# A change to a kernel

A Trainium2 kernel in Tile for eight cores. Each change is traced through the code before it is run; then its result is given, and at the end why.

## The inputs

From the reference program:

~~~python
kernel_name = 'mk_conv_preact_d2_conv_nhwc32_825e79'
~~~

The reference program's inputs, by name, type and shape, before any split over the cores:

~~~text
x: bfloat16 [16, 256, 32, 32]
L0_conv_pos_embedding: bfloat16 [1, 1024, 256]
L0_conv_w_qkv: bfloat16 [256, 384]
L0_conv_w_out: bfloat16 [128, 256]
L0_conv_b_out: bfloat16 [256]
L0_conv_w_ff1: bfloat16 [256, 128]
L0_conv_b_ff1: bfloat16 [128]
L0_conv_w_ff2: bfloat16 [128, 256]
L0_conv_b_ff2: bfloat16 [256]
L0_conv_g1: bfloat16 [256]
L0_conv_beta1: bfloat16 [256]
L0_conv_g2: bfloat16 [256]
L0_conv_beta2: bfloat16 [256]
L1_conv_rel_h: bfloat16 [1, 256, 1, 32]
L1_conv_rel_w: bfloat16 [1, 256, 32, 1]
L1_conv_gate_w: bfloat16 [256, 256, 3]
L1_conv_gate_b: bfloat16 [256]
L1_conv_in_proj_w: bfloat16 [1024, 256]
L1_conv_conv_w: bfloat16 [512, 1, 4]
L1_conv_conv_b: bfloat16 [512]
L1_conv_x_proj_w: bfloat16 [144, 512]
L1_conv_dt_proj_w: bfloat16 [512, 16]
L1_conv_dt_proj_b: bfloat16 [512]
L1_conv_A_log: bfloat16 [512, 64]
L1_conv_D: bfloat16 [512]
L1_conv_out_proj_w: bfloat16 [256, 512]
~~~

## The kernel

This version passes the check below. Lines that stand in the diff are not repeated here, as marked.

~~~python
import concourse.bass as bass
from concourse import mybir
from concourse.masks import make_identity
BF = mybir.dt.bfloat16
F32 = mybir.dt.float32
AL = mybir.AluOpType
# ... lines 7 to 14 stand in the diff
    v = ap.unsqueeze(dim)
    shape = list(v.shape)
    shape[dim] = n
    return v.to_broadcast(shape)
def kernel(tc, ins, outs):
    nc = tc.nc
    ts = bass.ts
    V, S, P, G, Y = nc.vector, nc.scalar, nc.tensor, nc.gpsimd, nc.sync
    def I(k):
        for p in ("", "L0_conv_", "L1_conv_"):
            if p + k in ins:
                return ins[p + k]
        raise KeyError(k)
    pers_cm = tc.sbuf_pool(name="pers", bufs=1)
    pers = pers_cm.__enter__()
    dram_cm = tc.tile_pool(name="dr", bufs=1, space=bass.MemoryType.DRAM)
# ... lines 31 to 46 stand in the diff
    wp = wp_cm.__enter__()
    def col(name, n, key=None):
        t = wp.tile([128, n], BF, name=name + "_b")
        Y.dma_start(out=t[:], in_=I(key or name)[:].rearrange("(n p) -> p n", p=128), allow_slow_non_contiguous=True)
        f = wb.tile([128, n], F32, name=name + "_f")
        G.tensor_copy(f[:], t[:])
        return f
    x_sb = wp.tile([128, 2, 2, L], BF, name="x_sb")
    xin = I("x")
    for b in range(2):
        for ct in range(2):
            Y.dma_start(out=x_sb[:, ct, b, :], in_=xin[b, ts(ct, 128)].rearrange("c h w -> c (h w)"))
    pos_sb = wp.tile([128, 8, 256], BF, name="pos_sb")
    S.dma_start(out=pos_sb[:], in_=I("pos_embedding")[0].rearrange("(k p) c -> p k c", p=128))
    wqkv = wp.tile([128, 2, 384], BF, name="wqkv")
    S.dma_start(out=wqkv[:], in_=I("w_qkv")[:, :].rearrange("(k p) e -> p k e", p=128))
    wout = wp.tile([128, 256], BF, name="wout")
    S.dma_start(out=wout[:], in_=I("w_out")[:, :])
    wff1 = wp.tile([128, 2, 128], BF, name="wff1")
    S.dma_start(out=wff1[:], in_=I("w_ff1")[:, :].rearrange("(k p) e -> p k e", p=128))
    wff2 = wp.tile([128, 256], BF, name="wff2")
    S.dma_start(out=wff2[:], in_=I("w_ff2")[:, :])
    g1, be1 = col("g1", 2), col("beta1", 2)
    g2, be2 = col("g2", 2), col("beta2", 2)
    bout, bff2 = col("b_out", 2), col("b_ff2", 2)
    bff1 = col("b_ff1", 1)
    gateb = col("gate_b", 2)
    convb = col("conv_b", 4)
    dtb = col("dt_proj_b", 4)
    Dc = col("D", 4)
    inw = wp.tile([128, 8, 256], BF, name="inw")
    S.dma_start(out=inw[:], in_=I("in_proj_w")[:, :].rearrange("(k p) c -> p k c", p=128))
    gatew = wp.tile([128, 2, 768], BF, name="gatew")
    S.dma_start(out=gatew[:], in_=I("gate_w")[:, :, :].rearrange("(k p) c t -> p k (c t)", p=128))
    convw_b = wp.tile([128, 4, 4], BF, name="convw_b")
    S.dma_start(out=convw_b[:], in_=I("conv_w")[:, 0, :].rearrange("(k p) t -> p k t", p=128))
    convw = wp.tile([128, 4, 4], F32, name="convw")
    G.tensor_copy(convw[:], convw_b[:])
    xpw = wp.tile([128, 512], BF, name="xpw")
    S.dma_start(out=xpw[:], in_=I("x_proj_w")[0:128, :])
    xpw2 = wp.tile([16, 512], BF, name="xpw2")
    S.dma_start(out=xpw2[:], in_=I("x_proj_w")[128:144, :])
    dtw = wp.tile([128, 4, 16], BF, name="dtw")
# ... lines 90 to 98 stand in the diff
    for b in range(2):
        S.dma_start(out=alog[:].rearrange("(q b) j n -> q b j n", b=2)[:, b],
                    in_=I("A_log")[:, :].rearrange("(j q) n -> q j n", j=8))
        S.dma_start(out=bint_b[:].rearrange("(q b) j -> q b j", b=2)[:, b],
                    in_=I("dt_proj_b")[:].rearrange("(j q) -> q j", j=8), allow_slow_non_contiguous=True)
    bint = wb.tile([128, 8], F32, name="bint")
    G.tensor_copy(bint[:], bint_b[:])
    eps5 = wb.tile([128, 1], F32, name="eps5")
    V.memset(eps5[:], 1e-5)
    ones_g = wb.tile([128, 128], BF, name="ones_g")
# ... lines 109 to 120 stand in the diff
    pm = pm_cm.__enter__()
    pt_cm = tc.psum_pool(name="pt", bufs=1)
    pt = pt_cm.__enter__()
    def mm(shape=(128, 512)):
        return pm.tile(list(shape), F32, name="mm", tag="mm")
    def tp():
        return pt.tile([128, 1024], BF, name="tp", tag="tp")
    posT = wp.tile([128, 2, L], BF, name="posT")
    for ct in range(2):
        t = tp()
        for k in range(8):
            P.transpose(t[:, ts(k, 128)], pos_sb[:, k, ts(ct, 128)], ident[:])
        S.copy(posT[:, ct, :], t[:])
    def center(w, g, n, name):
        wg = wp.tile([128, 2, n], BF, name=name + "_g")
        for k in range(2):
            V.tensor_scalar(out=wg[:, k, :], in0=w[:, k, :], scalar1=g[:, k:k + 1], scalar2=None, op0=AL.mult)
        m = mm()
        for k in range(2):
            P.matmul(m[:, :n], lhsT=ones_c[:], rhs=wg[:, k, :], start=k == 0, stop=k == 1)
        wc = wp.tile([128, 2, n], BF, name=name + "_c")
        for k in range(2):
            V.tensor_tensor(out=wc[:, k, :], in0=wg[:, k, :], in1=m[:, :n], op=AL.subtract)
        return wc
    def bias_of(w, be, lo, extra, name):
        beb = wp.tile([128, 2], BF, name=name + "_bb")
        V.tensor_copy(beb[:], be[:])
        m = mm()
        for k in range(2):
            P.matmul(m[:, 0:1], lhsT=w[:, k, lo:lo + 128], rhs=beb[:, k:k + 1], start=k == 0, stop=k == 1)
        t = wp.tile([128, 1], F32, name=name)
        if extra is None:
            V.tensor_copy(t[:], m[:, 0:1])
        else:
            V.tensor_tensor(out=t[:], in0=m[:, 0:1], in1=extra[:, 0:1], op=AL.add)
        return t
    wqkv_c = center(wqkv, g1, 384, "wqkv")
    qb0 = bias_of(wqkv, be1, 0, None, "qb0")
    kb = bias_of(wqkv, be1, 128, None, "kb")
    vb = bias_of(wqkv, be1, 256, None, "vb")
    qscale = 32 ** -0.5
    qb = wp.tile([128, 1], F32, name="qb")
# ... lines 163 to 168 stand in the diff
            S.activation(sq[:, ct], src[:, ct], AF.Square)
        st = wp.tile([128, 2, 2, 2, 16], F32, name="gn_st", tag="gn_st")
        for b in range(2):
            for q in range(2):
                for s, z in enumerate((src, sq)):
                    m = mm()
                    for ct in range(2):
                        P.matmul(m[:], lhsT=ones_g[:], rhs=z[:, ct, b, ts(q, 512)], start=ct == 0, stop=ct == 1)
                    V.tensor_reduce(out=st[:, s, b, q, :], in_=m[:].rearrange("p (h g w) -> p g h w", g=16, w=2),
                                    axis=AX.XY, op=AL.add)
        me = wp.tile([128, 2, 2, 16], F32, name="gn_me", tag="gn_me")
        V.tensor_tensor(out=me[:], in0=st[:, :, :, 0, :], in1=st[:, :, :, 1, :], op=AL.add)
        var = wp.tile([128, 2, 16], F32, name="gn_var", tag="gn_var")
        V.tensor_tensor(out=var[:], in0=me[:, 0], in1=me[:, 0], op=AL.mult)
        V.tensor_tensor(out=var[:], in0=me[:, 1], in1=var[:], op=AL.subtract)
        V.tensor_scalar(out=var[:], in0=var[:], scalar1=0.0, scalar2=None, op0=AL.max)
        S.activation(var[:], var[:], AF.Ln, bias=eps5[:])
        S.activation(var[:], var[:], AF.Exp, scale=-0.5)
        sc = wp.tile([128, 2, 16, 2], BF, name=name + "_sc")
        sh = wp.tile([128, 2, 16, 2], BF, name=name + "_sh")
        nm = wp.tile([128, 2, 16], F32, name="gn_nm", tag="gn_nm")
        V.scalar_tensor_tensor(out=nm[:], in0=me[:, 0], scalar=-1.0, in1=var[:], op0=AL.mult, op1=AL.mult)
        V.tensor_copy(sc[:], _rep(var[:], 3, 2))
        V.tensor_copy(sh[:], _rep(nm[:], 3, 2))
        return (sc[:].rearrange("p b g w -> p b (g w)"), sh[:].rearrange("p b g w -> p b (g w)"))
    sc1, sh1 = group_norm_coefs(x_sb, "gn1", wp)
    tok = wp.tile([128, 2, 2, L], BF, name="tok")
    def hw(ap):
        return ap.rearrange("p (h w) -> p h w", w=32)
    for b in range(2):
        for ct in range(2):
            d = tok[:, ct, b, :]
            V.tensor_tensor(out=hw(d), in0=hw(x_sb[:, ct, b, :]), in1=_rep(sc1[:, b], 1, 32), op=AL.mult)
            V.tensor_tensor(out=d, in0=d, in1=posT[:, ct, :], op=AL.add)
            V.tensor_tensor(out=hw(d), in0=hw(d), in1=_rep(sh1[:, b], 1, 32), op=AL.add)
    def ln_scaled(src, name):
        dst = wp.tile([128, 2, 2, L], BF, name="ln_out", tag="b8")
        for b in range(2):
            for q in range(2):
                sl = ts(q, 512)
                sq = wp.tile([128, 2, 512], BF, name="ln_sq", tag="ln_sq", bufs=2)
                S.activation(sq[:], src[:, :, b, sl], AF.Square)
                mean, e2 = mm(), mm()
                for ct in range(2):
                    P.matmul(mean[:], lhsT=ones_c[:], rhs=src[:, ct, b, sl], start=ct == 0, stop=ct == 1)
                for ct in range(2):
                    P.matmul(e2[:], lhsT=ones_c[:], rhs=sq[:, ct, :], start=ct == 0, stop=ct == 1)
                m2 = wp.tile([128, 512], F32, name="ln_m2", tag="ln_m2", bufs=2)
                S.activation(m2[:], mean[:], AF.Square)
                V.tensor_tensor(out=m2[:], in0=e2[:], in1=m2[:], op=AL.subtract)
                V.tensor_scalar(out=m2[:], in0=m2[:], scalar1=0.0, scalar2=None, op0=AL.max)
                S.activation(m2[:], m2[:], AF.Ln, bias=eps5[:])
                rs = wp.tile([128, 512], BF, name="ln_rs", tag="ln_rs", bufs=2)
                S.activation(rs[:], m2[:], AF.Exp, scale=-0.5)
                V.tensor_tensor(out=dst[:, :, b, sl], in0=src[:, :, b, sl], in1=_rep(rs[:], 1, 2), op=AL.mult)
        return dst
    tn = ln_scaled(tok, "ln1")
    qT = wp.tile([128, 2, L], BF, name="qT")
    kT = wp.tile([128, 2, L], BF, name="kT")
    vv = wp.tile([128, 2, 8, 128], BF, name="vv")
    for b in range(2):
        for q in range(2):
            sl = ts(q, 512)
            m = mm()
            for ct in range(2):
                P.matmul(m[:], lhsT=wqkv_c[:, ct, 0:128], rhs=tn[:, ct, b, sl], start=ct == 0, stop=ct == 1)
            S.activation(qT[:, b, sl], m[:], AF.Identity, bias=qb[:], scale=qscale)
            m = mm()
            for ct in range(2):
                P.matmul(m[:], lhsT=wqkv_c[:, ct, 128:256], rhs=tn[:, ct, b, sl], start=ct == 0, stop=ct == 1)
            S.activation(kT[:, b, sl], m[:], AF.Identity, bias=kb[:])
            m = mm()
            for k in range(4):
                for ct in range(2):
                    P.matmul(m[:, ts(k, 128)], lhsT=tn[:, ct, b, q * 512 + k * 128:q * 512 + k * 128 + 128],
                             rhs=wqkv_c[:, ct, 256:384], start=ct == 0, stop=ct == 1)
            V.tensor_copy(vv[:, b, 4 * q:4 * q + 4, :], m[:].rearrange("p (k e) -> p k e", k=4))
    pt_cm.__exit__(None, None, None)
    ps_cm = tc.psum_pool(name="ps", bufs=2)
    ps = ps_cm.__enter__()
    pp_cm = tc.psum_pool(name="pp", bufs=1)
    pp = pp_cm.__enter__()
    oT = wp.tile([128, 2, L], BF, name="oT")
    it = 0
    for b in range(2):
        for qt in range(8):
            o_sb = wp.tile([128, 128], BF, name="o_sb", tag="o_sb", bufs=2)
            rsum = wp.tile([128, 4], F32, name="rsum", tag="rsum", bufs=2)
            O = pm.tile([128, 4, 32], F32, name="O", tag="mm")
            for h in range(4):
                hs = slice(32 * h, 32 * h + 32)
                sc = ps.tile([128, L], F32, name="sc", tag="sc")
                for q in range(2):
                    P.matmul(sc[:, ts(q, 512)], lhsT=qT[hs, b, ts(qt, 128)], rhs=kT[hs, b, ts(q, 512)], start=True, stop=True)
                nmx = wp.tile([128, 1], F32, name="nmx", tag="nmx", bufs=4)
                V.tensor_reduce(out=nmx[:], in_=sc[:], axis=AX.X, op=AL.max, negate=True)
                pr = wp.tile([128, L], BF, name="pr", tag="pr", bufs=3)
                S.activation(pr[:], sc[:], AF.Exp, bias=nmx[:], accum_out=rsum[:, h:h + 1])
                t = pp.tile([128, 8, 128], BF, name="ptp", tag="ptp")
                for k in range(8):
                    P.transpose(t[:, k, :], pr[:, ts(k, 128)], ident[:])
                prT = wp.tile([128, 8, 128], BF, name="prT", tag="prT", bufs=3)
                if it % 2 == 0:
                    S.copy(prT[:], t[:])
                else:
                    V.tensor_copy(prT[:], t[:])
                it += 1
                for k in range(8):
                    P.matmul(O[:, h, :], lhsT=prT[:, k, :], rhs=vv[:, b, k, hs], start=k == 0, stop=k == 7)
            rinv = wp.tile([128, 4], F32, name="rinv", tag="rinv", bufs=2)
            V.reciprocal(rinv[:], rsum[:])
            V.tensor_tensor(out=o_sb[:].rearrange("p (h e) -> p h e", h=4), in0=O[:], in1=_rep(rinv[:], 2, 32), op=AL.mult)
            t = pp.tile([128, 128], BF, name="otp", tag="otp")
            P.transpose(t[:], o_sb[:], ident[:])
            V.tensor_scalar(out=oT[:, b, ts(qt, 128)], in0=t[:], scalar1=vb[:], scalar2=None, op0=AL.add)
    pp_cm.__exit__(None, None, None)
    ps_cm.__exit__(None, None, None)
    pt_cm = tc.psum_pool(name="pt2", bufs=2)
    pt = pt_cm.__enter__()
    tok2 = wp.tile([128, 2, 2, L], BF, name="tok2")
    for b in range(2):
        for q in range(2):
            for ct in range(2):
                m = mm()
                P.matmul(m[:], lhsT=wout[:, ts(ct, 128)], rhs=oT[:, b, ts(q, 512)], start=True, stop=True)
                V.scalar_tensor_tensor(out=tok2[:, ct, b, ts(q, 512)], in0=m[:], scalar=bout[:, ct:ct + 1],
                                       in1=tok[:, ct, b, ts(q, 512)], op0=AL.add, op1=AL.add)
    tn2 = ln_scaled(tok2, "ln2")
    for b in range(2):
        for q in range(2):
            sl = ts(q, 512)
            m = mm()
            for ct in range(2):
                P.matmul(m[:], lhsT=wff1_c[:, ct, :], rhs=tn2[:, ct, b, sl], start=ct == 0, stop=ct == 1)
            hd = wp.tile([128, 512], BF, name="hd", tag="hd", bufs=2)
            S.activation(hd[:], m[:], AF.Gelu, bias=fb[:])
            for ct in range(2):
                m = mm()
                P.matmul(m[:], lhsT=wff2[:, ts(ct, 128)], rhs=hd[:], start=True, stop=True)
                tt = wp.tile([128, 512], F32, name="tt", tag="tt", bufs=2)
# ... lines 309 to 551 stand in the diff
~~~

## The check

Each version is built for the chip and then run in the instruction-level simulator with its race detector on. The run must end, and the outputs must be finite and agree with the reference within bounds. A version can fail by a data race, a semaphore race, a deadlock, NaN or inf, wrong values, a read of memory that it has not written, or a refusal by the build. The simulator fills memory that was never written with NaN and refuses most reads of bytes that still belong to an earlier tile. Tile gives a tile its slot at its first write; tiles of one tag take their slots in the order in which the code first writes them, while other ready work may be reordered; a deadlock over slots is found when the kernel is built. The race detector takes semaphore waits and drains, with what follows from them, as order. Queue order serves between TensorE's matmuls and transposes, except in the row-tile case below; on another engine it does not order a compute instruction's write after an earlier compute instruction's read, whatever the distance. It also counts as data races, when nothing orders them, two engines on one PSUM bank and 32-partition quadrant, reads included; two matmuls from different row tiles of one tiling mode into one bank and quadrant; and two Pool instructions in which different Q7 cores both read or both write the same 16 partitions, the cores being counted from each operand's start partition. A wait on an engine's compute instruction covers its earlier compute instructions. Most reads of SBUF or PSUM bytes last written under another tensor's name are refused, padding included.

## Change 1, to the kernel above

~~~diff
--- before.py
+++ after.py
@@ -7,8 +7,10 @@
 AF = mybir.ActivationFunctionType
 AX = mybir.AxisListType
 T = 32
+TB = 128
 L = 1024
-NCH = L // T
+CHUNKS = [(0, 8), (8, 8), (16, 16)] + [(t, T) for t in range(32, L, T)]
+PIECES = [(0, 256), (256, 256), (512, 256), (768, 192), (960, 64)]
 def input_shard_spec():
     return {"x": (("core_a", "core_b", "hbm"), None, None, None)}
 def _rep(ap, dim, n):
@@ -31,16 +33,14 @@
     dram = dram_cm.__enter__()
     ident = pers.tile([128, 128], BF, name="ident")
     make_identity(nc, ident[:])
-    dint = pers.tile([128, 8, L], BF, name="dint")
     Bt = pers.tile([128, L], F32, name="Bt")
     Cz = pers.tile([128, L, 2], BF, name="Cz")
     WoT = pers.tile([128, 4, 256], BF, name="WoT")
     diagD = pers.tile([128, 4, 128], BF, name="diagD")
-    ctx = pers.tile([128, 2, 2, L], BF, name="ctx")
     x1 = pers.tile([128, 2, 2, L], BF, name="x1")
-    xT = [[dram.tile([128, 512], BF, name=f"xT_{b}_{k}") for k in range(8)] for b in range(2)]
-    u_d = [dram.tile([128, 512], BF, name=f"u_d{k}") for k in range(16)]
-    sz_d = [dram.tile([128, 512], BF, name=f"sz_d{k}") for k in range(16)]
+    xT = [dram.tile([2, 128, 512], BF, name=f"xT_{k}") for k in range(L // TB)]
+    W = pers.tile([128, 8, 32, 64], BF, name="W")
+    G.memset(Cz[:], 0.0)
     wb_cm = tc.sbuf_pool(name="wb", bufs=1, side="right")
     wb = wb_cm.__enter__()
     wp_cm = tc.sbuf_pool(name="wp", bufs=1)
@@ -90,9 +90,9 @@
     S.dma_start(out=dtw[:], in_=I("dt_proj_w")[:, :].rearrange("(k p) r -> p k r", p=128))
     outw = wp.tile([128, 2, 512], BF, name="outw")
     S.dma_start(out=outw[:], in_=I("out_proj_w")[:, :].rearrange("(k p) d -> p k d", p=128))
-    relh = wb.tile([128, 2, 32], BF, name="relh")
+    relh = wp.tile([128, 2, 32], BF, name="relh")
     S.dma_start(out=relh[:], in_=I("rel_h")[0, :, 0, :].rearrange("(k p) w -> p k w", p=128))
-    relw = wb.tile([128, 2, 32], BF, name="relw")
+    relw = wp.tile([128, 2, 32], BF, name="relw")
     S.dma_start(out=relw[:], in_=I("rel_w")[0, :, :, 0].rearrange("(k p) w -> p k w", p=128))
     alog = wp.tile([128, 8, 64], BF, name="alog")
     bint_b = wp.tile([128, 8], BF, name="bint_b")
@@ -109,12 +109,14 @@
     V.memset(ones_g[:], 1.0 / 16384)
     ones_c = wp.tile([128, 128], BF, name="ones_c")
     V.memset(ones_c[:], 1.0 / 256)
-    aexp = wb.tile([128, 8, 64], BF, name="aexp")
+    aexp = wp.tile([128, 8, 64], BF, name="aexp")
     S.activation(aexp[:], alog[:], AF.Exp)
-    mask = wb.tile([128, 32], BF, name="mask")
+    mask = wp.tile([128, 32], BF, name="mask")
     mask_f = wp.tile([128, 32], F32, name="mask_f")
     V.tensor_reduce(out=mask_f[:], in_=ident[:].rearrange("p (g m) -> p m g", g=4), axis=AX.X, op=AL.add)
     V.tensor_scalar(out=mask[:], in0=mask_f[:], scalar1=-1.0, scalar2=None, op0=AL.mult)
+    for j in range(8):
+        G.tensor_tensor(out=W[:, j], in0=_rep(mask[:], 2, 64), in1=_rep(aexp[:, j, :], 1, 32), op=AL.mult)
     for k in range(4):
         G.tensor_scalar(out=diagD[:, k, :], in0=ident[:], scalar1=Dc[:, k:k + 1], scalar2=0.0, op0=AL.mult, op1=AL.add)
     pm_cm = tc.psum_pool(name="pm", bufs=2)
@@ -163,6 +165,52 @@
     V.tensor_scalar(out=qb[:], in0=qb0[:], scalar1=qscale, scalar2=None, op0=AL.mult)
     wff1_c = center(wff1, g2, 128, "wff1")
     fb = bias_of(wff1, be2, 0, bff1, "fb")
+    def transposed(dst, blocks):
+        for o, srcs in blocks:
+            t = tp()
+            off = 0
+            for s in srcs:
+                n = s.shape[0]
+                P.transpose(t[:s.shape[1], off:off + n], s, ident[:n, :n])
+                off += n
+            S.copy(o, t[:o.shape[0], :off])
+    wzT = wb.tile([128, 2, 512], BF, name="wzT")
+    transposed(None, [(wzT[:, ct, :], [inw[:, 4 + k, ts(ct, 128)] for k in range(4)]) for ct in range(2)])
+    wk = wp.tile([128, 4, 4, 256], BF, name="wk", tag="b8")
+    for d in range(4):
+        for k in range(4):
+            G.tensor_scalar(out=wk[:, d, k, :], in0=inw[:, d, :], scalar1=convw[:, d, k:k + 1], scalar2=0.0, op0=AL.mult, op1=AL.add)
+    wuT = wb.tile([128, 2, 4, 512], BF, name="wuT")
+    transposed(None, [(wuT[:, ct, k, :], [wk[:, d, k, ts(ct, 128)] for d in range(4)]) for ct in range(2) for k in range(4)])
+    wgT = wb.tile([128, 2, 3, 256], BF, name="wgT")
+    gv = gatew[:].rearrange("p k (c t) -> p k t c", t=3)
+    transposed(None, [(wgT[:, ct, k, :], [gv[:, o, k, ts(ct, 128)] for o in range(2)]) for ct in range(2) for k in range(3)])
+    transposed(None, [(WoT[:, k, :], [outw[:, o, ts(k, 128)] for o in range(2)]) for k in range(4)])
+    xpT = wb.tile([128, 4, 144], BF, name="xpT")
+    transposed(None, [(xpT[:, k, :], [xpw[:, ts(k, 128)], xpw2[:, ts(k, 128)]]) for k in range(4)])
+    dtL = wb.tile([128, 4, 2, 64], BF, name="dtL")
+    BL = wb.tile([128, 4, 2, 128], BF, name="BL")
+    CL = wb.tile([128, 4, 2, 128], BF, name="CL")
+    for t in (dtL, BL, CL):
+        G.memset(t[:], 0.0)
+    for b in range(2):
+        G.tensor_copy(dtL[:, :, b, 32 * b:32 * b + 16], xpT[:, :, 0:16])
+        G.tensor_copy(BL[:, :, b, ts(b, 64)], xpT[:, :, 16:80])
+        G.tensor_copy(CL[:, :, b, ts(b, 64)], xpT[:, :, 80:144])
+    dpad = wp.tile([128, 4, 2, 64], BF, name="dpad")
+    G.memset(dpad[:], 0.0)
+    for b in range(2):
+        G.tensor_copy(dpad[:, :, b, 32 * b:32 * b + 16], dtw[:])
+    wdT = [wb.tile([64, 512], BF, name=f"wdT{b}") for b in range(2)]
+    for b in range(2):
+        transposed(None, [(wdT[b][:, :], [dpad[:, k, b, :] for k in range(4)])])
+    wint = wb.tile([64, 8, 64, 2], BF, name="wint")
+    for b in range(2):
+        G.tensor_copy(wint[:, :, :, b], wdT[b][:].rearrange("r (j q) -> r j q", j=8))
+    hgateb = wb.tile([128, 2], F32, name="hgateb")
+    V.tensor_scalar(out=hgateb[:], in0=gateb[:], scalar1=0.5, scalar2=None, op0=AL.mult)
+    prel = wb.tile([128, 2, 32, 32], BF, name="prel")
+    G.tensor_tensor(out=prel[:], in0=_rep(relh[:], 2, 32), in1=_rep(relw[:], 3, 32), op=AL.add)
     def group_norm_coefs(src, name, wp):
         sq = wp.tile([128, 2, 2, L], BF, name="gn_sq", tag="b8")
         for ct in range(2):
@@ -309,243 +357,251 @@
                 V.scalar_tensor_tensor(out=tt[:], in0=m[:], scalar=bff2[:, ct:ct + 1], in1=tok2[:, ct, b, sl],
                                        op0=AL.add, op1=AL.add)
                 V.tensor_tensor(out=x1[:, ct, b, sl], in0=tt[:], in1=x_sb[:, ct, b, sl], op=AL.add)
-    def transposed(dst, blocks):
-        for o, srcs in blocks:
-            t = tp()
-            off = 0
-            for s in srcs:
-                n = s.shape[0]
-                P.transpose(t[:s.shape[1], off:off + n], s, ident[:n, :n])
-                off += n
-            S.copy(o, t[:o.shape[0], :off])
-    wzT = wb.tile([128, 2, 512], BF, name="wzT")
-    transposed(None, [(wzT[:, ct, :], [inw[:, 4 + k, ts(ct, 128)] for k in range(4)]) for ct in range(2)])
-    wk = wp.tile([128, 4, 4, 256], BF, name="wk", tag="b8")
-    for d in range(4):
-        for k in range(4):
-            G.tensor_scalar(out=wk[:, d, k, :], in0=inw[:, d, :], scalar1=convw[:, d, k:k + 1], scalar2=0.0, op0=AL.mult, op1=AL.add)
-    wuT = wb.tile([128, 2, 4, 512], BF, name="wuT")
-    transposed(None, [(wuT[:, ct, k, :], [wk[:, d, k, ts(ct, 128)] for d in range(4)]) for ct in range(2) for k in range(4)])
-    wgT = wb.tile([128, 2, 3, 256], BF, name="wgT")
-    gv = gatew[:].rearrange("p k (c t) -> p k t c", t=3)
-    transposed(None, [(wgT[:, ct, k, :], [gv[:, o, k, ts(ct, 128)] for o in range(2)]) for ct in range(2) for k in range(3)])
-    transposed(None, [(WoT[:, k, :], [outw[:, o, ts(k, 128)] for o in range(2)]) for k in range(4)])
-    xpT = wb.tile([128, 4, 144], BF, name="xpT")
-    transposed(None, [(xpT[:, k, :], [xpw[:, ts(k, 128)], xpw2[:, ts(k, 128)]]) for k in range(4)])
-    dtL = wb.tile([128, 4, 2, 64], BF, name="dtL")
-    BL = wb.tile([128, 4, 2, 128], BF, name="BL")
-    CL = wb.tile([128, 4, 2, 128], BF, name="CL")
-    for t in (dtL, BL, CL):
-        G.memset(t[:], 0.0)
-    for b in range(2):
-        G.tensor_copy(dtL[:, :, b, 32 * b:32 * b + 16], xpT[:, :, 0:16])
-        G.tensor_copy(BL[:, :, b, ts(b, 64)], xpT[:, :, 16:80])
-        G.tensor_copy(CL[:, :, b, ts(b, 64)], xpT[:, :, 80:144])
-    dpad = wp.tile([128, 4, 2, 64], BF, name="dpad")
-    G.memset(dpad[:], 0.0)
-    for b in range(2):
-        G.tensor_copy(dpad[:, :, b, 32 * b:32 * b + 16], dtw[:])
-    wdT = [wb.tile([64, 512], BF, name=f"wdT{b}") for b in range(2)]
-    for b in range(2):
-        transposed(None, [(wdT[b][:, :], [dpad[:, k, b, :] for k in range(4)])])
-    wint = wb.tile([64, 8, 64, 2], BF, name="wint")
-    for b in range(2):
-        G.tensor_copy(wint[:, :, :, b], wdT[b][:].rearrange("r (j q) -> r j q", j=8))
+    sc2, sh2 = group_norm_coefs(x1, "gn2", wp)
+    wp2_sc = wb.tile([128, 2, 2, 32], BF, name="wp2_sc")
+    for n, z in enumerate((sc2, sh2)):
+        V.tensor_copy(wp2_sc[:, n], z)
+    pt_cm.__exit__(None, None, None)
+    pm_cm.__exit__(None, None, None)
     wp_cm.__exit__(None, None, None)
     pw_cm = tc.sbuf_pool(name="pw", bufs=1)
     pw = pw_cm.__enter__()
-    W = pw.tile([128, 8, 32, 64], BF, name="W")
-    for j in range(8):
-        G.tensor_tensor(out=W[:, j], in0=_rep(mask[:], 2, 64), in1=_rep(aexp[:, j, :], 1, 32), op=AL.mult)
-    wc_cm = tc.sbuf_pool(name="wc", bufs=1)
-    wc = wc_cm.__enter__()
-    sc2, sh2 = group_norm_coefs(x1, "gn2", wc)
-    xs = wb.tile([128, 2, 2, L + 6], BF, name="xs")
+    xs = pw.tile([128, 2, 2, L + 6], BF, name="xs")
     V.memset(xs[:, :, :, 0:4], 0.0)
     V.memset(xs[:, :, :, L + 4:L + 6], 0.0)
     for b in range(2):
         for ct in range(2):
-            rh = wc.tile([128, 32], BF, name="rh", tag="rh", bufs=2)
-            V.tensor_tensor(out=rh[:], in0=relh[:, ct, :], in1=sh2[:, b], op=AL.add)
-            p2 = wc.tile([128, 32, 32], BF, name="p2", tag="p2", bufs=2)
-            V.tensor_tensor(out=p2[:], in0=_rep(rh[:], 1, 32), in1=_rep(relw[:, ct, :], 2, 32), op=AL.add)
             d = hw(xs[:, ct, b, 4:4 + L])
-            V.tensor_tensor(out=d, in0=hw(x1[:, ct, b, :]), in1=_rep(sc2[:, b], 1, 32), op=AL.mult)
-            V.tensor_tensor(out=d, in0=d, in1=p2[:], op=AL.add)
-    u = wc.tile([128, 4, 2, L], BF, name="u")
-    for b in range(2):
-        for q in range(2):
-            for d in range(4):
-                m = mm()
+            V.tensor_tensor(out=d, in0=hw(x1[:, ct, b, :]), in1=_rep(wp2_sc[:, 0, b], 1, 32), op=AL.mult)
+            V.tensor_tensor(out=d, in0=d, in1=_rep(wp2_sc[:, 1, b], 1, 32), op=AL.add)
+            V.tensor_tensor(out=d, in0=d, in1=prel[:, ct], op=AL.add)
+    fins = {n: pw.tile([128, 2, 2, n], BF, name=f"fin{n}") for n in sorted({n for _, n in PIECES})}
+    sp_cm = tc.sbuf_pool(name="sp", bufs=2)
+    sp = sp_cm.__enter__()
+    pa_cm = tc.psum_pool(name="pa", bufs=2)
+    pa = pa_cm.__enter__()
+    def bank():
+        return pa.tile([128, 512], F32, name="pre", tag="pre")
+    blk = {}
+    def project(k):
+        t0 = k * TB
+        r = blk[k] = {}
+        u = r["u"] = sp.tile([128, 4, 2, TB], BF, name="u", tag="u")
+        for dp in range(2):
+            m = bank()
+            for dd in range(2):
+                d = 2 * dp + dd
                 n = 0
-                for k in range(4):
+                for c in range(4):
                     for ct in range(2):
-                        o = 4 + q * 512 - 3 + k
-                        P.matmul(m[:], lhsT=wuT[:, ct, k, ts(d, 128)], rhs=xs[:, ct, b, o:o + 512], start=n == 0, stop=n == 7)
+                        o = 4 + t0 - 3 + c
+                        P.matmul(m[:, ts(dd, 256)], lhsT=wuT[:, ct, c, ts(d, 128)], rhs=xs[:, ct, :, o:o + TB], start=n == 0, stop=n == 7)
                         n += 1
-                S.activation(u[:, d, b, ts(q, 512)], m[:], AF.Silu, bias=convb[:, d:d + 1])
-    dtT = wb.tile([64, L], BF, name="dtT")
-    G.memset(Cz[:], 0.0)
-    for q in range(2):
-        sl = ts(q, 512)
-        for kind, Lw in ((0, dtL), (1, BL), (2, CL)):
-            m = mm()
+                S.activation(u[:, d].rearrange("p b t -> p (b t)"), m[:, ts(dd, 256)], AF.Identity, bias=convb[:, d:d + 1])
+                yield
+        sz = r["sz"] = sp.tile([128, 4, 2, TB], BF, name="sz", tag="sz")
+        for dp in range(2):
+            m = bank()
+            for dd in range(2):
+                d = 2 * dp + dd
+                for ct in range(2):
+                    P.matmul(m[:, ts(dd, 256)], lhsT=wzT[:, ct, ts(d, 128)], rhs=xs[:, ct, :, 4 + t0:4 + t0 + TB], start=ct == 0, stop=ct == 1)
+            S.copy(sz[:, 2 * dp:2 * dp + 2].rearrange("p d b t -> p (d b t)"), m[:])
+            yield
+        cx = r["cx"] = sp.tile([128, 2, 2, TB], BF, name="cx", tag="cx")
+        m = bank()
+        for o in range(2):
             n = 0
-            mp = 64 if kind == 0 else 128
+            for c in range(3):
+                for ct in range(2):
+                    st = 4 + t0 - 1 + c
+                    P.matmul(m[:, ts(o, 256)], lhsT=wgT[:, ct, c, ts(o, 128)], rhs=xs[:, ct, :, st:st + TB], start=n == 0, stop=n == 5)
+                    n += 1
+            S.activation(cx[:, o].rearrange("p b t -> p (b t)"), m[:, ts(o, 256)], AF.Identity, bias=hgateb[:, o:o + 1], scale=0.5)
+            yield
+        S.activation(u[:], u[:], AF.Silu)
+        S.activation(sz[:], sz[:], AF.Silu)
+        S.activation(cx[:], cx[:], AF.Tanh)
+        G.tensor_scalar(out=cx[:], in0=cx[:], scalar1=0.5, scalar2=0.5, op0=AL.mult, op1=AL.add)
+        yield
+        m = bank()
+        for kind, Lw, mp in ((0, BL, 128), (1, CL, 128), (2, dtL, 64)):
+            n = 0
             for b in range(2):
                 for d in range(4):
-                    P.matmul(m[:mp, :], lhsT=Lw[:, d, b, :], rhs=u[:, d, b, sl], start=n == 0, stop=n == 7)
+                    P.matmul(m[:mp, ts(kind, TB)], lhsT=Lw[:, d, b, :], rhs=u[:, d, b, :], start=n == 0, stop=n == 7)
                     n += 1
-            if kind == 0:
-                V.tensor_copy(dtT[:, sl], m[:64, :])
-            elif kind == 1:
-                V.tensor_copy(Bt[:, sl], m[:])
-            else:
+        dtT = sp.tile([64, TB], BF, name="dtT", tag="dtT")
+        S.copy(dtT[:], m[:64, ts(2, TB)])
+        S.copy(Bt[:, t0:t0 + TB], m[:, 0:TB])
+        for b in range(2):
+            S.copy(Cz[ts(b, 64), t0:t0 + TB, b], m[ts(b, 64), ts(1, TB)])
+        yield
+        di_f = sp.tile([128, 8, TB], F32, name="di_f", tag="di_f", bufs=1)
+        for jj in range(2):
+            m = bank()
+            for j4 in range(4):
+                j = 4 * jj + j4
+                P.matmul(m[:, ts(j4, TB)], lhsT=wint[:, j].rearrange("r q b -> r (q b)"), rhs=dtT[:], start=True, stop=True)
+                S.activation(di_f[:, j, :], m[:, ts(j4, TB)], AF.Identity, bias=bint[:, j:j + 1])
+            yield
+        dn_f = sp.tile([128, 4, 2, TB], F32, name="dn_f", tag="dn_f", bufs=1)
+        for dp in range(2):
+            m = bank()
+            for dd in range(2):
+                d = 2 * dp + dd
                 for b in range(2):
-                    V.tensor_copy(Cz[ts(b, 64), sl, b], m[ts(b, 64), :])
-    for q in range(2):
-        sl = ts(q, 512)
-        for j in range(8):
-            m = mm()
-            P.matmul(m[:], lhsT=wint[:, j].rearrange("r q b -> r (q b)"), rhs=dtT[:, sl], start=True, stop=True)
-            S.activation(dint[:, j, sl], m[:], AF.Softplus, bias=bint[:, j:j + 1])
-    xx = wc.tile([128, 4, 2, L], BF, name="xx")
-    for b in range(2):
-        for q in range(2):
-            sl = ts(q, 512)
+                    P.matmul(m[:, ts(2 * dd + b, TB)], lhsT=wdT[b][:, ts(d, 128)], rhs=dtT[:], start=True, stop=True)
+                S.activation(dn_f[:, d].rearrange("p b t -> p (b t)"), m[:, ts(dd, 256)], AF.Identity, bias=dtb[:, d:d + 1])
+            yield
+        dint = r["dint"] = sp.tile([128, 8, TB], BF, name="dint", tag="dint")
+        xx = sp.tile([128, 4, 2, TB], BF, name="xx", tag="xx", bufs=1)
+        S.activation(dint[:], di_f[:], AF.Softplus)
+        S.activation(xx[:], dn_f[:], AF.Softplus)
+        yield
+        for d in range(4):
+            (V if k == 0 else G).tensor_tensor(out=xx[:, d], in0=xx[:, d], in1=u[:, d], op=AL.mult)
+            yield
+        t = pa.tile([128, 2, 512], BF, name="pret", tag="pre")
+        for b in range(2):
             for d in range(4):
-                m = mm()
-                P.matmul(m[:], lhsT=wdT[b][:, ts(d, 128)], rhs=dtT[:, sl], start=True, stop=True)
-                dn = wc.tile([128, 512], BF, name="dn", tag="dn", bufs=2)
-                S.activation(dn[:], m[:], AF.Softplus, bias=dtb[:, d:d + 1])
-                V.tensor_tensor(out=xx[:, d, b, sl], in0=dn[:], in1=u[:, d, b, sl], op=AL.mult)
-    for k in range(8):
-        for b in range(2):
-            t = tp()
-            for d in range(4):
-                P.transpose(t[:, ts(d, 128)], xx[:, d, b, ts(k, 128)], ident[:])
-            xt = wc.tile([128, 512], BF, name="xt", tag="xt", bufs=3)
-            V.tensor_copy(xt[:], t[:, 0:512])
-            Y.dma_start(out=xT[b][k][:], in_=xt[:])
-    szt = wc.tile([128, 16, 4, 2, 64], BF, name="szt")
-    for b in range(2):
-        for q in range(2):
-            for d in range(4):
-                m = mm()
-                for ct in range(2):
-                    P.matmul(m[:], lhsT=wzT[:, ct, ts(d, 128)], rhs=xs[:, ct, b, 4 + q * 512:4 + q * 512 + 512], start=ct == 0, stop=ct == 1)
-                S.activation(szt[:, 8 * q:8 * q + 8, d, b, :], m[:].rearrange("p (k t) -> p k t", t=64), AF.Silu)
-    for k in range(16):
-        S.dma_start(out=sz_d[k][:], in_=szt[:, k].rearrange("p d b t -> p (d b t)"))
-        S.dma_start(out=u_d[k][:].rearrange("p (d b t) -> p d b t", d=4, b=2), in_=u[:, :, :, ts(k, 64)])
-    for b in range(2):
-        for q in range(2):
-            for o in range(2):
-                m = mm()
-                n = 0
-                for k in range(3):
-                    for ct in range(2):
-                        s = 4 + q * 512 - 1 + k
-                        P.matmul(m[:], lhsT=wgT[:, ct, k, ts(o, 128)], rhs=xs[:, ct, b, s:s + 512], start=n == 0, stop=n == 5)
-                        n += 1
-                S.activation(ctx[:, o, b, ts(q, 512)], m[:], AF.Sigmoid, bias=gateb[:, o:o + 1])
-    pt_cm.__exit__(None, None, None)
-    pm_cm.__exit__(None, None, None)
-    wc_cm.__exit__(None, None, None)
-    wb_cm.__exit__(None, None, None)
-    sp_cm = tc.sbuf_pool(name="sp", bufs=2)
-    sp = sp_cm.__enter__()
-    fin_cm = tc.sbuf_pool(name="finp", bufs=1, side="right")
-    fin = fin_cm.__enter__().tile([128, 2, 2, L], BF, name="fin")
-    pa_cm = tc.psum_pool(name="pa", bufs=2)
-    pa = pa_cm.__enter__()
+                P.transpose(t[:, b, ts(d, 128)], xx[:, d, b, :], ident[:])
+        xt = sp.tile([128, 2, 512], BF, name="xt", tag="xt", bufs=1)
+        S.copy(xt[:], t[:])
+        Y.dma_start(out=xT[k][:].rearrange("b t d -> t b d"), in_=xt[:])
+        yield
     def make_decay_piece(at, c, q):
+        t0, n = CHUNKS[c]
         j, hh = q // 2, q % 2
+        dint = blk[t0 // TB]["dint"]
+        lo = t0 % TB
         t = pa.tile([128, 2, 16, T], F32, name="arg", tag="arg")
         for i in range(16):
             for g2 in range(2):
                 g = 2 * hh + g2
-                P.matmul(t[:, g2, i, :], lhsT=W[32 * g:32 * g + 32, j, 2 * i:2 * i + 2, :].rearrange("p a n -> p (a n)"),
-                         rhs=dint[32 * g:32 * g + 32, j, ts(c, T)], start=True, stop=True)
-        S.activation(at[:, :, 32 * q:32 * q + 32].rearrange("p t (a i) -> p t a i", a=2),
-                     t[:].rearrange("p a i t -> p t a i"), AF.Exp)
+                P.matmul(t[:, g2, i, :n], lhsT=W[32 * g:32 * g + 32, j, 2 * i:2 * i + 2, :].rearrange("p a n -> p (a n)"),
+                         rhs=dint[32 * g:32 * g + 32, j, lo:lo + n], start=True, stop=True)
+        S.activation(at[:, :n, 32 * q:32 * q + 32].rearrange("p t (a i) -> p t a i", a=2),
+                     t[:, :, :, :n].rearrange("p a i t -> p t a i"), AF.Exp)
     def new_a():
         return sp.tile([128, T, 512], BF, name="a", tag="a", bufs=2)
+    for _ in project(0):
+        pass
     a_cur = new_a()
     for q in range(16):
         make_decay_piece(a_cur, 0, q)
+    ov = outs[0][:, :, :, :].rearrange("(r b) (o p) h w -> o b p r (h w)", b=2, p=128)
     h = [None, None]
-    yps = None
-    xb = None
-    for c in range(NCH):
-        a_nxt = new_a() if c + 1 < NCH else None
-        for tl in range(T):
-            t = c * T + tl
-            if t % 4 == 0:
-                xb = sp.tile([128, 4, 512], BF, name="xb", tag="xb", bufs=3)
-                for b in range(2):
-                    src = xT[b][t // 128][t % 128:t % 128 + 4, :].rearrange("t d -> (t d)").unsqueeze(0).to_broadcast([64, 2048])
-                    Y.dma_start(out=xb[ts(b, 64)].rearrange("p t d -> p (t d)"), in_=src)
-            if t % 64 == 0:
-                k = t // 64
-                ut = sp.tile([128, 4, 2, 64], BF, name="ut", tag="ut")
-                Y.dma_start(out=ut[:].rearrange("p d b t -> p (d b t)"), in_=u_d[k][:])
-                szk = sp.tile([128, 4, 2, 64], BF, name="szk", tag="szk")
-                Y.dma_start(out=szk[:].rearrange("p d b t -> p (d b t)"), in_=sz_d[k][:])
-                yps = pa.tile([128, 4, 64, 2], F32, name="yps", tag="yps")
+    yps = xb = fin = a_nxt = gen = None
+    ci = 0
+    done = 0
+    piece = iter(PIECES)
+    cur_piece = None
+    sent = None
+    def finish_piece(sent):
+        (p0, pn), cm, cc, recv, every = sent
+        cc.wait_inc(recv, 16, acquire=[every[:]])
+        cm.__exit__(None, None, None)
+        ev = every[:].rearrange("p r (o b t) -> o b p r t", o=2, b=2)
+        for o in range(2):
+            for b in range(2):
+                Y.dma_start(out=ov[o, b][:, :, p0:p0 + pn], in_=ev[o, b])
+    for t in range(L):
+        tl = t - CHUNKS[ci][0]
+        if tl == CHUNKS[ci][1]:
+            ci += 1
+            tl = 0
+            a_cur = a_nxt
+        if tl == 0:
+            a_nxt = new_a() if ci + 1 < len(CHUNKS) else None
+            done = 0
+        if t % TB == 0:
+            gen = project(t // TB + 1) if t + TB < L else None
+            blk.pop(t // TB - 1, None)
+        now = blk[t // TB]
+        tb = t % TB
+        if t % 4 == 0:
+            xb = sp.tile([128, 4, 512], BF, name="xb", tag="xb", bufs=3)
+            for b in range(2):
+                src = xT[t // TB][b, tb:tb + 4, :].rearrange("t d -> (t d)").unsqueeze(0).to_broadcast([64, 2048])
+                Y.dma_start(out=xb[ts(b, 64)].rearrange("p t d -> p (t d)"), in_=src)
+        if t % 64 == 0:
+            yps = pa.tile([128, 4, 64, 2], F32, name="yps", tag="yps")
+            for d in range(4):
+                P.matmul(yps[:, d].rearrange("p t b -> p b t"), lhsT=diagD[:, d, :], rhs=now["u"][:, d, :, tb:tb + 64], start=d == 0, stop=False, skip_group_check=True)
+        bt = sp.tile([128, 512], BF, name="bt", tag="bt", bufs=6)
+        G.tensor_scalar(out=bt[:], in0=xb[:, t % 4, :], scalar1=Bt[:, t:t + 1], scalar2=0.0, op0=AL.mult, op1=AL.add)
+        nh = [None, None]
+        g = [None, None]
+        if t == 0:
+            for z in range(2):
+                nh[z] = bt[:, ts(z, 256)]
+        else:
+            for z in range(2):
+                g[z] = sp.tile([128, 256], BF, name=f"g{z}", tag=f"g{z}", bufs=2)
+                V.tensor_tensor(out=g[z][:], in0=a_cur[:, tl, ts(z, 256)], in1=h[z], op=AL.mult)
+            for z in range(2):
+                hn = sp.tile([128, 256], BF, name=f"h{z}", tag=f"h{z}", bufs=8)
+                V.tensor_tensor(out=hn[:], in0=g[z][:], in1=bt[:, ts(z, 256)], op=AL.add)
+                nh[z] = hn[:]
+        h = nh
+        if a_nxt is not None:
+            want = (16 * (tl + 1) + CHUNKS[ci][1] - 1) // CHUNKS[ci][1]
+            while done < min(want, 16):
+                make_decay_piece(a_nxt, ci + 1, done)
+                done += 1
+        for d in range(4):
+            P.matmul(yps[:, d, t % 64, :], lhsT=h[d // 2][:, ts(d % 2, 128)], rhs=Cz[:, t, :], start=False, stop=True, skip_group_check=True)
+        if gen is not None and tb >= 16 and tb % 3 == 0:
+            next(gen, None)
+        if gen is not None and tb == 92:
+            for _ in gen:
+                pass
+        if cur_piece is None:
+            cur_piece = next(piece)
+            fin = fins[cur_piece[1]]
+        if sent is not None and t == sent[0][0] + sent[0][1] + 40:
+            finish_piece(sent)
+            sent = None
+        if t % 64 == 63:
+            last = t == L - 1
+            E = V if last else G
+            yg = sp.tile([128, 4, 2, 64], BF, name="yg", tag="yg", bufs=1)
+            sl = slice(tb - 63, tb + 1)
+            if last:
+                V.tensor_tensor(out=yg[:], in0=yps[:].rearrange("p d t b -> p d b t"), in1=now["sz"][:, :, :, sl], op=AL.mult)
+            else:
+                S.copy(yg[:], yps[:].rearrange("p d t b -> p d b t"))
+                G.tensor_tensor(out=yg[:], in0=yg[:], in1=now["sz"][:, :, :, sl], op=AL.mult)
+            op = bank()
+            opv = op[:, 0:256].rearrange("p (o b t) -> p o b t", o=2, b=2)
+            for o in range(2):
                 for d in range(4):
-                    P.matmul(yps[:, d].rearrange("p t b -> p b t"), lhsT=diagD[:, d, :], rhs=ut[:, d], start=d == 0, stop=False, skip_group_check=True)
-            bt = sp.tile([128, 512], BF, name="bt", tag="bt", bufs=4)
-            G.tensor_scalar(out=bt[:], in0=xb[:, t % 4, :], scalar1=Bt[:, t:t + 1], scalar2=0.0, op0=AL.mult, op1=AL.add)
-            nh = [None, None]
-            g = [None, None]
-            if t == 0:
-                for z in range(2):
-                    nh[z] = bt[:, ts(z, 256)]
+                    P.matmul(opv[:, o], lhsT=WoT[:, d, ts(o, 128)], rhs=yg[:, d], start=d == 0, stop=d == 3)
+            xm = sp.tile([128, 2, 2, 64], BF, name="xm", tag="xm", bufs=1)
+            if last:
+                V.tensor_tensor(out=xm[:], in0=opv, in1=now["cx"][:, :, :, sl], op=AL.mult)
             else:
-                for z in range(2):
-                    g[z] = sp.tile([128, 256], BF, name=f"g{z}", tag=f"g{z}", bufs=2)
-                    V.tensor_tensor(out=g[z][:], in0=a_cur[:, tl, ts(z, 256)], in1=h[z], op=AL.mult)
-                for z in range(2):
-                    hn = sp.tile([128, 256], BF, name=f"h{z}", tag=f"h{z}", bufs=8)
-                    V.tensor_tensor(out=hn[:], in0=g[z][:], in1=bt[:, ts(z, 256)], op=AL.add)
-                    nh[z] = hn[:]
-            h = nh
-            if a_nxt is not None and tl % 2 == 0:
-                make_decay_piece(a_nxt, c + 1, tl // 2)
-            for d in range(4):
-                P.matmul(yps[:, d, t % 64, :], lhsT=h[d // 2][:, ts(d % 2, 128)], rhs=Cz[:, t, :], start=False, stop=True, skip_group_check=True)
-            if t % 64 == 63:
-                k = t // 64
-                yg = sp.tile([128, 4, 2, 64], BF, name="yg", tag="yg")
-                V.tensor_tensor(out=yg[:], in0=yps[:].rearrange("p d t b -> p d b t"), in1=szk[:], op=AL.mult)
-                op = pa.tile([128, 2, 2, 64], F32, name="op", tag="op", bufs=1)
-                for o in range(2):
-                    for d in range(4):
-                        P.matmul(op[:, o], lhsT=WoT[:, d, ts(o, 128)], rhs=yg[:, d], start=d == 0, stop=d == 3)
-                sl = ts(k, 64)
-                xm = sp.tile([128, 2, 2, 64], BF, name="xm", tag="xm")
-                V.tensor_tensor(out=xm[:], in0=op[:], in1=ctx[:, :, :, sl], op=AL.mult)
-                V.tensor_tensor(out=fin[:, :, :, sl], in0=xm[:], in1=x1[:, :, :, sl], op=AL.add)
-        a_cur = a_nxt
+                S.copy(xm[:], opv)
+                G.tensor_tensor(out=xm[:], in0=xm[:], in1=now["cx"][:, :, :, sl], op=AL.mult)
+            f0 = t - 63 - cur_piece[0]
+            E.tensor_tensor(out=fin[:, :, :, f0:f0 + 64], in0=xm[:], in1=x1[:, :, :, t - 63:t + 1], op=AL.add)
+            if t + 1 == sum(cur_piece):
+                if sent is not None:
+                    finish_piece(sent)
+                pn = cur_piece[1]
+                every = sp.tile([128, 8, 4 * pn], BF, name="every", tag="every", bufs=1)
+                mine = fin[:].rearrange("p o b t -> p (o b t)")
+                cm = tc.collective(replica_groups=[list(range(8))], shared_outs=[every[:]], sems=1)
+                cc = cm.__enter__()
+                (recv,) = cc.sems
+                cc.remote_dma_broadcast_einops(every[:], mine, remote_sem=recv, repeat="R p f -> S p R f")
+                sent = (cur_piece, cm, cc, recv, every)
+                cur_piece = None
+    finish_piece(sent)
     pa_cm.__exit__(None, None, None)
     sp_cm.__exit__(None, None, None)
-    ep_cm = tc.sbuf_pool(name="ep", bufs=1)
-    ep = ep_cm.__enter__()
-    every = ep.tile([128, 8, 4096], BF, name="every")
-    mine = fin[:].rearrange("p a b t -> p (a b t)")
-    with tc.collective(replica_groups=[list(range(8))], shared_outs=[every[:]], sems=1) as cc:
-        (recv,) = cc.sems
-        cc.remote_dma_broadcast_einops(every[:], mine, remote_sem=recv, repeat="R p f -> S p R f")
-        cc.wait_inc(recv, 16, acquire=[every[:]])
-    ov = outs[0][:, :, :, :].rearrange("(r b) (o p) h w -> o b p r (h w)", b=2, p=128)
-    ev = every[:].rearrange("p r (o b t) -> o b p r t", o=2, b=2)
-    engs = [nc.sync, nc.scalar]
-    for o in range(2):
-        for b in range(2):
-            engs[b].dma_start(out=ov[o, b], in_=ev[o, b])
-    ep_cm.__exit__(None, None, None)
-    fin_cm.__exit__(None, None, None)
     pw_cm.__exit__(None, None, None)
+    wb_cm.__exit__(None, None, None)
     dram_cm.__exit__(None, None, None)
     pers_cm.__exit__(None, None, None)
~~~

### Trace

1. Hunks in order.
- Constants: `TB = 128`, `CHUNKS` (8, 8, 16, then 32s), `PIECES` (256, 256, 256, 192, 64; sum 1024).
- `pers`: `dint` and `ctx` go, `W` moves in. `xT` becomes 8 DRAM tiles; `u_d` and `sz_d` go; `Cz` memset is early.
- `relh`, `relw`, `aexp`, `mask` move from `wb` to `wp`. `W` is filled early on Pool.
- Weight transposes move before the norms, on the one-buffer `pt` pool; `hgateb` and `prel` join `wb`.
- Tail: `wp2_sc` joins `wb`; `xs` and three `fins` sit in `pw`. Projection runs per 128-step block inside the scan, from pools `sp` and `pa`. Output goes in five collectives through tag `every`. `wb` now closes after `sp`.

2. PSUM in the scan. Tag `pre` is 2 KiB (f32 [512], or bf16 [2,512]), two slots: 2 banks. `arg` [2,16,32] f32 is 4 KiB, two slots: 4 banks. `yps` [4,64,2] f32 is 2 KiB, two slots: 2 banks. The total is exactly 8 banks, and `pt_cm.__exit__` and `pm_cm.__exit__` precede `pa`. PSUM space holds.

3. Do row tiles share a bank in `arg`? `t[:, g2, i, :n]` steps 16*32*4 = 2048 bytes per `g2`, so row group 2hh goes to one bank and 2hh+1 to the next. Slots rotate by two and `hh` is the parity of q; a reused slot waits for the Exp read in any case. No row-tile clash here. For n = 8 only the first 8 columns of each i are written, and the Exp reads `t[:, :, :, :n]`, so unwritten columns are not read.

4. Accumulation groups in one `pre` bank. In `project`, dd = 0 finishes its 8 matmuls before dd = 1 starts with `start=n == 0`. The second clear removes only bits; per the Trainium skill's PSUM page, data stays. The activation of half 0 against the matmuls of half 1 touches one bank, and Tile tracks that within one tensor. The BL, CL, dtL groups use columns 0-127, 128-255, 256-383, one after another. Numbers are kept.

5. Bounds of `xs`, width 1030. Block 0, c = 0: start 1, end 129. Block 7, t0 = 896, c = 3: start 900, end 1028. Gate: 4+896-1+2 = 901 to 1029. All inside, and the two memsets with the `d` writes cover 0-3, 4-1027, 1028-1029.

6. Moved transposes. `tp()` uses `pt`, open at that point, with a 2 KiB slot. `wk` shares `b8` with `gn_sq` and `ln_out`; all are written in code order, and `wk`'s readers are the transposes printed right after. `relh` and `mask` are read before `wp` closes (`prel`, `W`). `hw` and `_rep` exist before the tail. `sc2`, `sh2` live in `wp`, and are copied to `wp2_sc` before its exit. No missing writer.

7. Does the generator finish in time? Steps run at tb = 18, 21, ...; at tb == 92 the rest is drained. A yield count: 4 (u) + 2 (sz) + 2 (cx) + 1 + 1 + 2 + 2 + 1 + 4 + 1 = 20; steps from 18 to 90 are 25, so it ends sooner. The first decay piece of the next block's chunk is traced at about tb = 96, after `dint` of block k+1 exists: with 32-step chunks, chunk (128,32) is prefetched while chunk (96,32) runs, tl = 0 at tb = 96. That order holds.

8. Chunk (0,8): `want` at tl = 0 is (16+7)//8 = 2, at tl = 7 it is 16, so all 16 pieces exist before the swap. At chunk 32: (16+31)//32 = 1, ending at 16. Good.

9. Collectives: piece 0 ends at t = 255, `finish_piece` at t = 296, before the next write to `fin256` at t = 319. The last pair: piece 768 ends at t = 959, finish at 1000, before 1023. `every` has one slot, and each finish precedes the next `every`. The code of `tc.collective` is not printed, so its remote handshake cannot be read here.

10. SBUF, per partition, in bytes. Which pools are open together in the scan? `pers`, `wb`, `pw`, `sp`; only `wp` has closed.
`pers`: ident 256, Bt 4096, Cz 4096, WoT 2048, diagD 1024, x1 8192, W 8*32*64*2 = 32768. Sum 52480.

11. `wb`: eleven `col` f32 tiles padded to 32: 352; bint and eps5 64; ones_g 256; wzT 2048; wuT 8192; wgT 3072; xpT 1152; dtL 1024; BL 2048; CL 2048; two wdT 2048 (64 partitions still reserve the bytes); wint 2048; hgateb 32; prel 4096; wp2_sc 256. Sum 28736.
`pw`: xs 2*2*1030*2 = 8240, padded 8256; fins 512 + 1536 + 2048 = 4096. Sum 12352.

12. `sp` (default two slots): u 4096, sz 4096, cx 2048, dtT 512, di_f 4096, dn_f 4096, dint 4096, xx 2048, xt 2048; a 2*32*512*2 = 65536; xb 3*4096 = 12288; bt 6*1024 = 6144; g0 and g1 2048; h0 and h1 2*8*512 = 8192; yg 1024; xm 512; every, the largest of its tag, 8*1024*2 = 16384. Running: 27136 through xt, 92672 with a, 104960, 111104, 113152, 121344, 122368, 122880, 139264.

13. Total 52480 + 28736 + 12352 + 139264 = 232832. The Trainium skill's SBUF page gives 224 KiB active, 229376 bytes, and about 208 KiB, 212992, after the descriptor scratch. The sum passes the usable figure by 19840 and the whole SRAM by 3456. Could a pool have closed earlier? `wb_cm.__exit__` stands after `sp_cm.__exit__`, and `wb` tiles such as `wuT`, `BL`, `wint` are read in every block, so no.

14. Did the passing version meet this? There `wb` closed before `sp`, and `every` (65536) opened after `sp` closed: pers 44288 + W 32768 + sp 99328 + fin 8192 = 184576. It fit; the change adds wb, xs, the block buffers and `every` on top. The difference resolves the count.

15. Weighing: the scan's arithmetic, banks and order show no fault in the printed lines; the remote handshake is the open place. The space total is certain on every schedule and met when the pools are laid out, before any run. The forecast is that the build refuses for lack of SBUF; the doubt left is how the unseen allocator reserves slots.

Verdict before the run: the build refuses it (chance of passing: 19 in 100).

### Result

The version was refused by the build.

~~~text
ValueError: Not enough space for pool "sp" with 136 kb per partition, max_allocated=0 in MemoryType.SB. There was 116.46875 kb per partition left
Pool allocated at kernel.py:380
~~~

## Why change 1 failed

Another version passed the same check. Against the failing version:

~~~diff
--- before.py
+++ after.py
@@ -10,7 +10,7 @@
 TB = 128
 L = 1024
 CHUNKS = [(0, 8), (8, 8), (16, 16)] + [(t, T) for t in range(32, L, T)]
-PIECES = [(0, 256), (256, 256), (512, 256), (768, 192), (960, 64)]
+PIECES = [(t, 128) for t in range(0, 896, 128)] + [(896, 64), (960, 64)]
 def input_shard_spec():
     return {"x": (("core_a", "core_b", "hbm"), None, None, None)}
 def _rep(ap, dim, n):
@@ -209,7 +209,7 @@
         G.tensor_copy(wint[:, :, :, b], wdT[b][:].rearrange("r (j q) -> r j q", j=8))
     hgateb = wb.tile([128, 2], F32, name="hgateb")
     V.tensor_scalar(out=hgateb[:], in0=gateb[:], scalar1=0.5, scalar2=None, op0=AL.mult)
-    prel = wb.tile([128, 2, 32, 32], BF, name="prel")
+    prel = wp.tile([128, 2, 32, 32], BF, name="prel")
     G.tensor_tensor(out=prel[:], in0=_rep(relh[:], 2, 32), in1=_rep(relw[:], 3, 32), op=AL.add)
     def group_norm_coefs(src, name, wp):
         sq = wp.tile([128, 2, 2, L], BF, name="gn_sq", tag="b8")
@@ -363,10 +363,7 @@
         V.tensor_copy(wp2_sc[:, n], z)
     pt_cm.__exit__(None, None, None)
     pm_cm.__exit__(None, None, None)
-    wp_cm.__exit__(None, None, None)
-    pw_cm = tc.sbuf_pool(name="pw", bufs=1)
-    pw = pw_cm.__enter__()
-    xs = pw.tile([128, 2, 2, L + 6], BF, name="xs")
+    xs = wb.tile([128, 2, 2, L + 6], BF, name="xs")
     V.memset(xs[:, :, :, 0:4], 0.0)
     V.memset(xs[:, :, :, L + 4:L + 6], 0.0)
     for b in range(2):
@@ -375,6 +372,9 @@
             V.tensor_tensor(out=d, in0=hw(x1[:, ct, b, :]), in1=_rep(wp2_sc[:, 0, b], 1, 32), op=AL.mult)
             V.tensor_tensor(out=d, in0=d, in1=_rep(wp2_sc[:, 1, b], 1, 32), op=AL.add)
             V.tensor_tensor(out=d, in0=d, in1=prel[:, ct], op=AL.add)
+    wp_cm.__exit__(None, None, None)
+    pw_cm = tc.sbuf_pool(name="pw", bufs=1)
+    pw = pw_cm.__enter__()
     fins = {n: pw.tile([128, 2, 2, n], BF, name=f"fin{n}") for n in sorted({n for _, n in PIECES})}
     sp_cm = tc.sbuf_pool(name="sp", bufs=2)
     sp = sp_cm.__enter__()
@@ -445,19 +445,18 @@
                 P.matmul(m[:, ts(j4, TB)], lhsT=wint[:, j].rearrange("r q b -> r (q b)"), rhs=dtT[:], start=True, stop=True)
                 S.activation(di_f[:, j, :], m[:, ts(j4, TB)], AF.Identity, bias=bint[:, j:j + 1])
             yield
-        dn_f = sp.tile([128, 4, 2, TB], F32, name="dn_f", tag="dn_f", bufs=1)
+        xx = sp.tile([128, 4, 2, TB], BF, name="xx", tag="xx", bufs=1)
         for dp in range(2):
             m = bank()
             for dd in range(2):
                 d = 2 * dp + dd
                 for b in range(2):
                     P.matmul(m[:, ts(2 * dd + b, TB)], lhsT=wdT[b][:, ts(d, 128)], rhs=dtT[:], start=True, stop=True)
-                S.activation(dn_f[:, d].rearrange("p b t -> p (b t)"), m[:, ts(dd, 256)], AF.Identity, bias=dtb[:, d:d + 1])
+                S.activation(xx[:, d].rearrange("p b t -> p (b t)"), m[:, ts(dd, 256)], AF.Identity, bias=dtb[:, d:d + 1])
             yield
         dint = r["dint"] = sp.tile([128, 8, TB], BF, name="dint", tag="dint")
-        xx = sp.tile([128, 4, 2, TB], BF, name="xx", tag="xx", bufs=1)
         S.activation(dint[:], di_f[:], AF.Softplus)
-        S.activation(xx[:], dn_f[:], AF.Softplus)
+        S.activation(xx[:], xx[:], AF.Softplus)
         yield
         for d in range(4):
             (V if k == 0 else G).tensor_tensor(out=xx[:, d], in0=xx[:, d], in1=u[:, d], op=AL.mult)
@@ -521,7 +520,7 @@
         now = blk[t // TB]
         tb = t % TB
         if t % 4 == 0:
-            xb = sp.tile([128, 4, 512], BF, name="xb", tag="xb", bufs=3)
+            xb = sp.tile([128, 4, 512], BF, name="xb", tag="xb", bufs=2)
             for b in range(2):
                 src = xT[t // TB][b, tb:tb + 4, :].rearrange("t d -> (t d)").unsqueeze(0).to_broadcast([64, 2048])
                 Y.dma_start(out=xb[ts(b, 64)].rearrange("p t d -> p (t d)"), in_=src)
@@ -541,7 +540,7 @@
                 g[z] = sp.tile([128, 256], BF, name=f"g{z}", tag=f"g{z}", bufs=2)
                 V.tensor_tensor(out=g[z][:], in0=a_cur[:, tl, ts(z, 256)], in1=h[z], op=AL.mult)
             for z in range(2):
-                hn = sp.tile([128, 256], BF, name=f"h{z}", tag=f"h{z}", bufs=8)
+                hn = sp.tile([128, 256], BF, name=f"h{z}", tag=f"h{z}", bufs=4)
                 V.tensor_tensor(out=hn[:], in0=g[z][:], in1=bt[:, ts(z, 256)], op=AL.add)
                 nh[z] = hn[:]
         h = nh
~~~

The rule comes from the message: a pool must fit whole into the bytes the open pools leave in each partition. Pool `sp` adds up to 139264 bytes, the message's 136 kb: 65536 for `a`, 27136 for the block buffers u through xt, 16384 for `every`, 12288 for `xb`, 8192 for `h0`/`h1`, 6144 for `bt`, 2048 for `g0`/`g1`, 1536 for `yg` and `xm`. The printed tiles of `pers`, `wb` and `pw` take 52480 + 28736 + 12352 = 93568. The SBUF page's usable 208 KiB would leave 119424; the message gives 116.46875 kb, 119264. The shortfall is 20000 bytes. `wb` stays open because its weights are read in every block.

The repair cures it. In `sp`, the shorter `PIECES` halve `every` (8192), and dropping `dn_f`, one `xb` slot and four slots of each `h` save 4096 each: 20480 in all, leaving 118784. Outside `sp`, `fins` shrink by 2560 and `prel` moves to `wp`, saving 4096. In the repair `wp_cm.__exit__` comes after `xs` is built, so `xs` goes to `wb`. Room becomes 125920, 7136 to spare.

On a chip. The build refuses this version, so no program exists and nothing reaches a chip.

The trace in hindsight. Step 13 decided it, on the sums of steps 10 to 12. Recounted: `sp` is 139264, exactly the message's 136 kb; the printed total is 232832, which is 19840 over 212992. The message's shortfall is 20000, so 160 bytes are left that the printed tiles and the page's approximate 208 KiB do not account for. Step 14's 184576 for the passing kernel also holds, as do step 7's 20 yields against 25 steps.

The result settles step 15's doubt about the allocator: the full 136 kb was demanded at once. It does not settle step 9, which rested on unprinted collective code; for this version the remote handshake is not run. The trace named no second fault.

To carry over. When a change merges phases, so that weight and staging pools stay open beside the main loop's pool, sum every open pool's tags times their `bufs` in bytes against about 208 KiB per partition, taking the largest tile of each tag.
